# A change to a kernel

A Trainium2 kernel in raw Bass. Each change is traced through the code before it is run; then its result is given, and at the end why.

## The inputs

From the reference program:

~~~python
kernel_name = 'mk_flamingo_gated_d4_seqx_r8_4550b6'
~~~

The reference program's inputs, by name, type and shape:

~~~text
x: float32 [64, 64, 128]
ctx_1024: float32 [64, 64, 128]
fside_Bx16xSxS2_0: float32 [64, 16, 64, 64]
fside_SxS2_0: float32 [64, 64]
mask_Bx1xSxS2_ik1: int32 [64, 1, 64, 64]
mask_BxS2_bf0: bool [64, 64]
g_xattn: float32 [4]
g_ffn: float32 [4]
L0_xattn_Wq: float32 [128, 128]
L0_xattn_bq: float32 [128]
L0_xattn_Wk: float32 [128, 128]
L0_xattn_bk: float32 [128]
L0_xattn_Wv: float32 [128, 128]
L0_xattn_bv: float32 [128]
L0_xattn_Wo: float32 [128, 128]
L0_xattn_bo: float32 [128]
L0_ffn_Wg: float32 [128, 16]
L0_ffn_w1: float32 [16, 128, 512]
L0_ffn_w2: float32 [16, 512, 128]
L1_xattn_Wq: float32 [128, 128]
L1_xattn_bq: float32 [128]
L1_xattn_Wk: float32 [128, 128]
L1_xattn_bk: float32 [128]
L1_xattn_Wv: float32 [128, 128]
L1_xattn_bv: float32 [128]
L1_xattn_Wo: float32 [128, 128]
L1_xattn_bo: float32 [128]
L1_ffn_W_fc: float32 [512, 128]
L1_ffn_ln_w: float32 [512]
L1_ffn_ln_b: float32 [512]
L1_ffn_W_proj: float32 [128, 512]
L2_xattn_W: float32 [128, 128]
L2_xattn_b: float32 [128]
L2_ffn_gate_w: float32 [128, 8]
L2_ffn_gate_b: float32 [8]
L2_ffn_w1: float32 [8, 128, 512]
L2_ffn_b1: float32 [8, 512]
L2_ffn_w2: float32 [8, 512, 128]
L2_ffn_b2: float32 [8, 128]
L2_ffn_ln_g: float32 [128]
L2_ffn_ln_b: float32 [128]
L3_xattn_Wq: float32 [128, 512]
L3_xattn_Wkv: float32 [128, 1024]
L3_xattn_null_kv: float32 [2, 64]
L3_xattn_ln_q_g: float32 [512]
L3_xattn_ln_q_b: float32 [512]
L3_xattn_ln_out_g: float32 [512]
L3_xattn_ln_out_b: float32 [512]
L3_xattn_Wout: float32 [512, 128]
L3_ffn_Wr: float32 [128, 8]
L3_ffn_W1: float32 [8, 128, 512]
L3_ffn_W3: float32 [8, 128, 512]
L3_ffn_W2: float32 [8, 512, 128]
~~~

## The kernel

This version passes the check below. Parts that the changes do not touch are left out, as marked.

~~~python
from contextlib import ExitStack
import concourse.bass as bass
from concourse import mybir
F32 = mybir.dt.float32
BF16 = mybir.dt.bfloat16
I32 = mybir.dt.int32
U32 = mybir.dt.uint32
U8 = mybir.dt.uint8
ALU = mybir.AluOpType
ACT = mybir.ActivationFunctionType
AX = mybir.AxisListType
P = 128
B, S, D = 64, 64, 128
T = B * S
NT = T // P
H16, DH = 16, 8
HALF = H16 // 2
LN_EPS = 1e-5
# ... lines 19 to 24 stand in the diff
ROOT_GUESS = float(0x5F3759DF)
ROOT_STEPS = 3
class Core:
    def __init__(self, nc, ctx):
        self.nc, self.ctx = nc, ctx
        sb = self.sb
        self.x = sb("x", [P, NT, D])
        self.bn = sb("bn", [P, NT, 6])
        self.mean = sb("mean", [P, NT])
        self.rstd = sb("rstd", [P, NT])
        self.nmr = sb("nmr", [P, NT])
        self.ctxT = sb("ctxT", [P, T])
        self.ident = sb("ident", [P, P])
# ... lines 38 to 44 stand in the diff
        return self.ctx.enter_context(self.nc.sbuf_tensor(name, shape, dt))
class Phase:
    def __init__(self, nc, name):
        self.nc, self.name, self.ctx, self.sems = nc, name, ExitStack(), []
# ... lines 49 to 55 left out
    def sb(self, name, shape, dt=F32):
        return self.ctx.enter_context(self.nc.sbuf_tensor(f"{self.name}_{name}", shape, dt))
    def ps(self, name, shape, dt=F32):
        return self.ctx.enter_context(self.nc.psum_tensor(f"{self.name}_{name}", shape, dt))
    def sem(self, name):
        self.sems.append(self.nc.alloc_semaphore(f"{self.name}_{name}"))
        return self.sems[-1]
def reused(eng, sem, value):
    if not isinstance(value, int) or value > 0:
        eng.wait_ge(sem, value)
def flat(ap):
    return ap.rearrange("b s d -> (b s) d")
def setup(nc, core, x_dram, ctx_dram, g_xattn, g_ffn):
    G = 4
    with Phase(nc, "setup") as ph:
        g_raw = ph.sb("g_raw", [P, 8])
        raw = ph.sb("raw", [P, 2, G, D])
        turned = [ph.ps(f"turned{k}", [P, G * P]) for k in range(2)]
        x_in, g_in, ctx_in = ph.sem("x_in"), ph.sem("g_in"), [ph.sem("ctx_in0"), ph.sem("ctx_in1")]
        filled, ident_done = ph.sem("filled"), ph.sem("ident_done")
        turned_ready, ctxT_done = ph.sem("turned_ready"), ph.sem("ctxT_done")
        summed, gates_done = ph.sem("summed"), ph.sem("gates_done")
# ... lines 78 to 120 left out
def statistics(nc, ph, core, name=""):
    gap = ph.sb(f"{name}gap", [P, NT])
    spread = ph.sb(f"{name}spread", [P, NT])
    veps = ph.sb(f"{name}veps", [P, NT])
    y = ph.sb(f"{name}y", [P, NT])
    yy = ph.sb(f"{name}yy", [P, NT])
    stepped, nmr_ready = ph.sem(f"{name}stepped"), ph.sem(f"{name}nmr_ready")
    def on_vector(dve):
        V = nc.vector
        even, odd = core.bn[:, :, 1], core.bn[:, :, 4]
        V.tensor_tensor(gap[:, :], even, odd, ALU.subtract).then_inc(stepped, 1)
        V.tensor_tensor(spread[:, :], core.bn[:, :, 2], core.bn[:, :, 5], ALU.add).then_inc(stepped, 1)
        V.tensor_tensor(core.mean[:, :], even, odd, ALU.add).then_inc(stepped, 1)
        dve.wait_ge(stepped, 3)
        V.scalar_tensor_tensor(out=gap[:, :], in0=gap[:, :], scalar=0.25, in1=gap[:, :], op0=ALU.mult, op1=ALU.mult).then_inc(stepped, 1)
        V.tensor_scalar(spread[:, :], spread[:, :], 1.0 / D, LN_EPS, ALU.mult, ALU.add).then_inc(stepped, 1)
        V.tensor_scalar(core.mean[:, :], core.mean[:, :], 0.5, None, ALU.mult).then_inc(stepped, 1)
        dve.wait_ge(stepped, 6)
        V.tensor_tensor(veps[:, :], spread[:, :], gap[:, :], ALU.add).then_inc(stepped, 1)
        dve.wait_ge(stepped, 7)
        V.tensor_scalar(y[:, :].bitcast(I32), veps[:, :].bitcast(I32), -0.5, ROOT_GUESS, ALU.mult, ALU.add).then_inc(stepped, 1)
        dve.wait_ge(stepped, 8)
        for k in range(ROOT_STEPS):
            out = core.rstd if k == ROOT_STEPS - 1 else y
            V.tensor_tensor(yy[:, :], y[:, :], y[:, :], ALU.mult).then_inc(stepped, 1)
            dve.wait_ge(stepped, 9 + 3 * k)
            V.scalar_tensor_tensor(out=yy[:, :], in0=yy[:, :], scalar=-0.5, in1=veps[:, :], op0=ALU.mult, op1=ALU.mult).then_inc(stepped, 1)
            dve.wait_ge(stepped, 10 + 3 * k)
            V.scalar_tensor_tensor(out=out[:, :], in0=yy[:, :], scalar=1.5, in1=y[:, :], op0=ALU.add, op1=ALU.mult).then_inc(stepped, 1)
            dve.wait_ge(stepped, 11 + 3 * k)
        V.scalar_tensor_tensor(out=core.nmr[:, :], in0=core.mean[:, :], scalar=-1.0, in1=core.rstd[:, :], op0=ALU.mult, op1=ALU.mult
                               ).then_inc(nmr_ready, 1)
        dve.wait_ge(nmr_ready, 1)
    return on_vector, nmr_ready
def attention16(nc, core, name, gate, w_dram, b_dram, neg_steps, side=None, fills=()):
    G = 4
    HG = H16 // G
    R = P // G
# ... lines 159 to 161 left out
        bias = ph.sb("bias", [P, 3])
# ... lines 163 to 166 left out
        xn = ph.sb("xn", [P, 2, D])
# ... lines 168 to 184 left out
        ps_x, ps_q, ps_k, ps_v = ps_a[:, 0:P], ps_a[:, 0:P], ps_a[:, P:2 * P], ps_a[:, 2 * P:4 * P]
        ps_o, ps_oT, ps_y = ps_b[:, 0:18 * HALF], ps_b[:, 2 * P:3 * P], ps_b[:, 3 * P:4 * P]
        scored = ps_s[:, :, 0:HG * S]
        side_buf = ph.sb("side", [P, SIDE, G, HG * S]) if side is not None else None
# ... lines 189 to 278 left out
                nc.tensor.transpose(ps_x, xn[:, t % 2, :], core.ident[:, :]).then_inc(s["xnT_ps"], 1)
# ... lines 280 to 383 left out
            def turned(t):
                if not is_tile(t):
                    return
                for k in range(2):
                    act.wait_ge(s["pT_ps"], 2 * t + k + 1)
                    reused(act, s["o_ps"], t)
                    nc.scalar.copy(pT[:, 4 * k:4 * k + 4, :], ps_t[:, 4 * k:4 * k + 4, :]).then_inc(s["pT_ready"], 1)
# ... lines 391 to 483 left out
def build(nc, a, out, stop):
    with ExitStack() as ctx:
        core = Core(nc, ctx)
        setup(nc, core, a["x"], a["ctx_1024"], a["g_xattn"], a["g_ffn"])
        def neg_of_mask(ph, neg, ready):
            raw = ph.sb("mask_raw", [P, NT, S], I32)
            mask_in = ph.sem("mask_in")
# ... lines 491 to 493 left out
            def vector(dve):
                dve.wait_ge(mask_in, 16)
                nc.vector.tensor_scalar(neg[:, :, :], raw[:, :, :], 0.0, MASKED, ALU.is_equal, ALU.mult).then_inc(ready, 1)
                dve.wait_ge(ready, 1)
            return dma, vector
        attention16(nc, core, "l0a", 0, [a[f"L0_xattn_W{c}"] for c in "qkvo"], [a[f"L0_xattn_b{c}"] for c in "qkvo"],
                    neg_of_mask, fills=[core.tables[k] for k in (("l0", "in"), ("l0", "out"), ("l3", "in"), ("l3", "out"))])
# ... lines 501 to 503 left out
class Routing:
    def __init__(self, ph, core, layer, top, experts):
        self.top, self.experts = top, experts
        self.rows_in, self.rows_out = core.tables[layer, "in"], core.tables[layer, "out"]
# ... lines 508 to 513 stand in the diff
    with Phase(nc, name) as ph:
        wg = ph.sb("wg", [P, E])
        bg = ph.sb("bg", [P, E])
        xT = ph.sb("xT", [P, 2, G * P])
        xn_all = ph.sb("xn_all", [P, NT, ROW])
        token_i = ph.sb("token_i", [P, NT], I32)
        lg = ph.sb("lg", [P, NT, E])
        tmp = ph.sb("tmp", [P, NT, E])
        picks = [ph.sb(f"pick{k}", [P, NT, E]) for k in range(top)]
        member = ph.sb("member", [P, NT, E])
        pos = ph.sb("pos", [P, NT, E])
        scan = [ph.sb(f"scan{k}", [P, NT, E]) for k in range(2)]
        best = ph.sb("best", [P, top, NT])
# ... lines 527 to 530 left out
        iota = ph.sb("iota", [P, E])
        before = ph.sb("before", [P, P])
        ones = ph.sb("ones", [P, P])
        total = ph.sb("total", [P, NT])
        ps_x = [ph.ps(f"ps_x{k}", [P, G * P]) for k in range(2)]
        ps_l = ph.ps("ps_l", [P, 512])
        ps_before = ph.ps("ps_before", [P, 512])
        ps_total = ph.ps("ps_total", [P, 512])
        NC = MAX_SLOTS // CHUNK
        if cap is None:
            starts_i = ph.sb("starts_i", [P, NC], I32)
            starts = ph.sb("starts", [P, NC])
            more = ph.sb("more", [P, E, NC])
# ... lines 544 to 547 left out
        step_sem = ph.sem("step")
# ... lines 549 to 552 left out
            sp.dma_start(wg[:, :], wg_dram).then_inc(sems["wg_in"], 16)
            if bg_dram is not None:
                sp.dma_start(bg[:, :], bg_dram.rearrange("(a n) -> a n", a=1).broadcast_to([P, E])).then_inc(sems["wg_in"], 16)
        @block.gpsimd
        def _(pool):
            pool.memset(ones[:, :], 1.0).then_inc(sems["filled"], 1)
            pool.iota(iota_i[:, :], [[1, E]], base=0, channel_multiplier=0).then_inc(sems["filled"], 1)
            if cap is None:
                pool.iota(starts_i[:, :], [[CHUNK, NC]], base=0, channel_multiplier=0).then_inc(sems["filled"], 1)
            pool.iota(token_i[:, :], [[P, NT]], base=0, channel_multiplier=1).then_inc(sems["filled"], 1)
            pool.memset(xn_all[:, :, D + 1:ROW], 0.0).then_inc(sems["filled"], 1)
            pool.wait_ge(sems["filled"], 5 if cap is None else 4)
            pool.tensor_copy(xn_all[:, :, D], token_i[:, :]).then_inc(sems["targets"], 1)
            pool.affine_select(out=before[:, :], in_=ones[:, :], compare_op=ALU.is_ge, fill=0.0, base=-1,
                               pattern=[[1, P]], channel_multiplier=-1).then_inc(sems["consts"], 1)
            pool.tensor_copy(iota[:, :], iota_i[:, :]).then_inc(sems["consts"], 1)
            if cap is None:
                pool.tensor_copy(starts[:, :], starts_i[:, :]).then_inc(sems["consts"], 1)
            for k in range(top):
                if k > 0:
                    pool.wait_ge(sems["scattered"], 16 * NT * k)
# ... lines 574 to 576 left out
                pool.wait_ge(sems["slots_ready"], k + 1)
# ... lines 578 to 581 left out
                    ).then_inc(sems["scattered"], 16)
            pool.wait_ge(sems["scattered"], 16 * NT * top)
        @block.tensor
        def _(pe):
            def turn(c):
                pe.wait_ge(sems["xn_ready"], G * (c + 1))
                reused(pe, sems["xT_ready"], c - 1)
                for g in range(G):
                    last = nc.tensor.transpose(ps_x[c % 2][:, g * P:(g + 1) * P], xn_all[:, c * G + g, 0:D], core.ident[:, :])
                last.then_inc(sems["xT_ps"], 1)
            def logits(c):
                pe.wait_ge(sems["xT_ready"], c + 1)
                for g in range(G):
                    t = c * G + g
                    last = nc.tensor.matmul(ps_l[:, t * E:(t + 1) * E], xT[:, c % 2, g * P:(g + 1) * P], wg[:, :], start=True, stop=True)
                last.then_inc(sems["l_ps"], 1)
            pe.wait_ge(sems["wg_in"], 16 if bg_dram is None else 32)
# ... lines 599 to 603 left out
            pe.wait_ge(sems["consts"], 2)
            pe.wait_ge(sems["member_ready"], 1)
# ... lines 606 to 622 left out
            dve.wait_ge(sems["wg_in"], 16 if bg_dram is None else 32)
# ... lines 624 to 627 left out
                                            core.rstd[:, bass.ts(t, 1)], ALU.subtract, ALU.mult).then_inc(sems["xn_ready"], 1)
# ... lines 629 to 637 left out
            dve.wait_ge(sems["consts"], 3 if cap is None else 2)
# ... lines 639 to 643 left out
            def over_experts(ap):
                return ap.unsqueeze(2).broadcast_to([P, NT, E])
            def over_tokens(ap):
                return ap.unsqueeze(1).broadcast_to([P, NT, E])
# ... lines 648 to 666 left out
                V.tensor_copy(member[:, :, :], picks[0][:, :, :]).then_inc(sems["member_ready"], 1)
                step(V.tensor_scalar(r.weight[:, 0, :], total[:, :], core.gates[:, gate:gate + 1], None, ALU.mult))
            else:
                V.tensor_tensor(member[:, :, :], picks[0][:, :, :], picks[1][:, :, :], ALU.add).then_inc(sems["member_ready"], 1)
# ... lines 671 to 724 left out
                V.tensor_copy(r.slot[:, k, :], choice_slot[:, :]).then_inc(sems["slots_ready"], 1)
                dve.wait_ge(sems["slots_ready"], k + 1)
def experts(nc, core, name, r, sets, inner, w1_dram, w2_dram, act_func, w3_dram=None, b1_dram=None, b2_dram=None, dynamic=False):
    F = w1_dram.shape[2]
    FC = F // P
    A = CHUNK // P
    BUFS = 4 if inner == 1 else 2
    STEP = BUFS * inner
    ROWS = 4 if STEP % 4 == 0 else 5
    with Phase(nc, name) as ph:
# ... lines 735 to 739 left out
        rows = ph.sb("rows", [P, ROWS, A, ROW])
        target = ph.sb("target", [P, 2, A], U32)
        xT = ph.sb("xT", [P, 2, CHUNK])
# ... lines 743 to 745 left out
        ps_x = ph.ps("ps_x", [P, CHUNK])
# ... lines 747 to 749 left out
        rows_in = [ph.sem(f"rows_in{k}") for k in range(ROWS)]
# ... lines 751 to 755 left out
        in_tiles = r.rows_in.rearrange("(n a p) d -> n p a d", p=P, a=A)
# ... lines 757 to 772 left out
        def _(sp):
            def load_set(u, k):
# ... lines 775 to 777 left out
                if dynamic:
                    at = r.chunk_expert[0:1, e:e + 1] if isinstance(e, int) else r.chunk_expert[0:1, bass.ts(e, 1)]
                    e = sp.value_load(at, min_val=0, max_val=r.experts - 1)
                sp.dma_start(w1[:, k, :], w1_dram[e, :, :]).then_inc(w_in[k], 16)
                if w3 is not None:
                    sp.dma_start(w3[:, k, :], w3_dram[e, :, :]).then_inc(w_in[k], 16)
                if b1 is not None:
                    sp.dma_start(b1[:, k, :], b1_dram[e, :, :]).then_inc(w_in[k], 16)
                if b2 is not None:
                    sp.dma_start(b2[:, k, :], b2_dram[e, :, :].broadcast_to([P, D])).then_inc(w_in[k], 16)
                sp.dma_start(w2[:, k, :, :], w2_tiles[e, :, :, :]).then_inc(w_in[k], 16)
            def one(u, c):
# ... lines 790 to 797 stand in the diff
            def turn(u, c):
                pe.wait_ge(rows_in[c % ROWS], u * (16 * (STEP // ROWS)) + 16 * (c // ROWS + 1))
                reused(pe, xT_ready, u * STEP + c)
                for a in range(A):
                    last = nc.tensor.transpose(ps_x[:, a * P:(a + 1) * P], rows[:, c % ROWS, a, 0:D], core.ident[:, :])
                last.then_inc(xT_ps, 1)
# ... lines 804 to 893 left out
def combine(nc, core, name, r, norm=None, gate=None):
    top = r.top
    GROUP = 8
# ... lines 897 to 902 left out
        added, summed = ph.sem("added"), ph.sem("summed")
# ... lines 904 to 969 left out
def ternary_ffn(nc, core, name, gate, wfcT_dram, wprojT_dram, ln_w, ln_b):
    F = wfcT_dram.shape[1]
    FC = F // P
    with Phase(nc, name) as ph:
        wfc = ph.sb("wfc", [P, F])
        wproj = ph.sb("wproj", [P, FC, D])
        pos = ph.sb("pos", [P, F])
# ... lines 977 to 985 left out
        ones = ph.sb("ones", [P, P])
        half = ph.sb("half", [P, 1])
        xn = ph.sb("xn", [P, 2, D])
# ... lines 989 to 992 left out
        bn = ph.sb("bn", [P, 2, 6])
# ... lines 994 to 996 left out
        ps_x = [ph.ps(f"ps_x{k}", [P, P]) for k in range(2)]
# ... lines 998 to 1050 left out
                nc.tensor.transpose(ps_x[k][:, :], xn[:, k, :], core.ident[:, :]).then_inc(s["xnT_ps"], 1)
# ... lines 1052 to 1100 left out
        def _(dve):
# ... lines 1102 to 1125 left out
            def normalise(t, k):
                reused(dve, s["xnT_ps"], t - 1)
                V.tensor_scalar(xn[:, k, :], core.x[:, t, :], core.mean[:, bass.ts(t, 1)], core.rstd[:, bass.ts(t, 1)],
                                ALU.subtract, ALU.mult).then_inc(s["xn_ready"], 1)
            @for_tile
            def variance(t, k):
# ... lines 1132 to 1135 left out
                V.bn_aggr(mv[:, k, :], bn[:, k, :]).then_inc(s["mv_ready"], 1)
                dve.wait_ge(s["mv_ready"], t + 1)
                V.tensor_scalar(ve[:, k, :], mv[:, k, 1:2], LN_EPS, None, ALU.add).then_inc(s["ve_ready"], 1)
            @for_tile
            def inner(t, k):
                dve.wait_ge(s["rs_ready"], t + 1)
                reused(dve, s["hT_ps"], t - 1)
                V.tensor_scalar(hn[:, k, :], h[:, k, :], mv[:, k, 0:1], rs[:, k, :], ALU.subtract, ALU.mult).then_inc(s["hn_ready"], 1)
            @for_tile
            def residual(t, k):
                dve.wait_ge(s["y_ps"], t + 1)
                V.scalar_tensor_tensor(out=core.x[:, t, :], in0=ps_y[k][:, :], scalar=core.gates[:, gate:gate + 1],
# ... lines 1148 to 1150 left out
                V.bn_stats(core.bn[:, t, :], core.x[:, t, :]).then_inc(s["summed"], 1)
            def step(t, k):
                inner(t + 1, 1 - k)
                normalise(t + 3, 1 - k)
# ... lines 1155 to 1161 stand in the diff
    with Phase(nc, name) as ph:
        wT = ph.sb("wT", [P, D])
        b = ph.sb("b", [P, 1])
        pad = ph.sb("pad", [P, 2, NT, S], U8)
        neg = ph.sb("neg", [P, NT, P])
# ... lines 1167 to 1173 stand in the diff
        nmx = ph.sb("nmx", [P, G])
        p = ph.sb("p", [P, G, P])
        den = ph.sb("den", [P, 2, G])
        rg = ph.sb("rg", [P, G])
# ... lines 1178 to 1183 stand in the diff
        root_on_vector, nmr_ready = statistics(nc, ph, core)
        block = ph.ctx.enter_context(nc.Block())
        def is_step(c):
            return 0 <= c < NSTEP
        @block.sync
        def _(sp):
            sp.dma_start(wT[:, :], wT_dram).then_inc(s["w_in"], 16)
            sp.dma_start(b[:, :], b_dram.rearrange("(r a) -> r a", a=1)).then_inc(s["w_in"], 16)
            src = pad_dram.rearrange("(a b) k -> a (b k)", a=1)
            sp.dma_start(pad[:, :, :, :].rearrange("p b n k -> p (b n k)"), src.broadcast_to([P, NT * P])).then_inc(s["pad_in"], 16)
            ctx_tiles = flat(ctx_dram).rearrange("(n p) d -> p n d", p=P)
# ... lines 1195 to 1200 stand in the diff
            pool.wait_ge(s["filled"], 1)
            for k in range(2):
# ... lines 1203 to 1214 stand in the diff
            def project_context(c):
                if not is_step(c):
# ... lines 1217 to 1219 left out
            def turn_x(c):
                if not is_step(c):
                    return
# ... lines 1223 to 1229 stand in the diff
                    return
# ... lines 1231 to 1233 left out
            def scores(c):
# ... lines 1235 to 1239 left out
                for g in range(G):
                    at = slice(g * P, (g + 1) * P)
# ... lines 1242 to 1251 left out
            def values(c):
                if not is_step(c):
                    return
                pe.wait_ge(cx_in[c * CX // NSTEP], 16)
                pe.wait_ge(s["pT_ready"], c + 1)
                reused(pe, s["x_ready"], c * G)
                for g in range(G):
# ... lines 1259 to 1271 stand in the diff
            act.wait_ge(s["w_in"], 32)
            def turned_x(c):
                if not is_step(c):
                    return
                act.wait_ge(s["xnT_ps"], c + 1)
                reused(act, s["p_ps"], c)
                nc.scalar.copy(xnT[:, :], ps_x[:, :]).then_inc(s["xnT_ready"], 1)
            def projected(c):
# ... lines 1280 to 1283 left out
                nc.scalar.activation(xp[:, c % 2, :], ps_p[:, :], ACT.Relu, bias=b[:, :]).then_inc(s["xp_ready"], 1)
            def exponent(c):
# ... lines 1286 to 1290 left out
                for g in range(G):
                    nc.scalar.activation(p[:, g, :], s1[:, g, :], ACT.Exp, bias=nmx[:, g:g + 1], accum_out=den[:, c % 2, g:g + 1]
                                         ).then_inc(s["p_ready"], 1)
            def turned(c):
                if not is_step(c):
                    return
# ... lines 1297 to 1307 stand in the diff
            root_on_vector(dve)
            def context(c):
# ... lines 1310 to 1323 left out
            def softmax(c):
# ... lines 1325 to 1331 left out
                V.tensor_reduce(nmx[:, :], s1[:, :, :], AX.X, ALU.max, negate=True).then_inc(s["max_ready"], 1)
            def residual(c):
# ... lines 1334 to 1336 left out
                V.reciprocal(rg[:, :], den[:, c % 2, :]).then_inc(s["den_ready"], 1)
                dve.wait_ge(s["den_ready"], c + 1)
                V.tensor_scalar(rgate[:, :], rg[:, :], core.gates[:, gate:gate + 1], None, ALU.mult).then_inc(s["rg_ready"], 1)
# ... lines 1340 to 1344 left out
                                           in1=core.x[:, t, :], op0=ALU.mult, op1=ALU.add).then_inc(s["x_ready"], 1)
                for g in range(G):
# ... lines 1347 to 1358 stand in the diff
    I = H * HD
    J = I // P
    E1 = HD + 1
    with Phase(nc, name) as ph:
# ... lines 1363 to 1374 left out
        ones = ph.sb("ones", [P, P])
# ... lines 1376 to 1380 left out
        xn = ph.sb("xn", [P, 3, D])
# ... lines 1382 to 1414 left out
        ps_x, ps_y, ps_m = ps_q[:, 0:P], ps_ym[:, 0:D], ps_ym[:, D:2 * D]
# ... lines 1416 to 1430 left out
            def load(dst, src):
                sp.dma_start(dst, src).then_inc(s["w_in"], 16)
# ... lines 1433 to 1531 left out
                nc.tensor.transpose(ps_x, xn[:, t % 3, :], core.ident[:, :]).then_inc(s["xnT_ps"], 1)
# ... lines 1533 to 1829 left out
def build_rest(nc, core, a, stop):
# ... lines 1831 to 1837 left out
    def neg_of_side(ph, neg, ready):
        pad = ph.sb("pad", [P, NT, S], U8)
        side = ph.sb("side_mask", [P, S])
        neg_in = ph.sem("neg_in")
        halved = ph.sem("halved")
        def dma(sp):
            for b in range(2):
                rows = slice(64 * b, 64 * b + 64)
                sp.dma_start(pad[rows, :, :].rearrange("p n k -> p (n k)"), a["mask_BxS2_bf0"][b:b + 1, :].broadcast_to([64, NT * S])
                             ).then_inc(neg_in, 16)
                sp.dma_start(side[rows, :], a["fside_SxS2_0"]).then_inc(neg_in, 16)
        def vector(dve):
            dve.wait_ge(neg_in, 64)
            nc.vector.tensor_scalar(side[:, :], side[:, :], 0.5, None, ALU.mult).then_inc(halved, 1)
            dve.wait_ge(halved, 1)
            nc.vector.scalar_tensor_tensor(out=neg[:, :, :], in0=pad[:, :, :], scalar=MASKED / 2,
                                           in1=side[:, :].unsqueeze(1).broadcast_to([P, NT, S]),
                                           op0=ALU.mult, op1=ALU.add).then_inc(ready, 1)
# ... lines 1856 to 1873 stand in the diff
    if stop <= 6:
        return
# ... lines 1876 to 1879 left out
    with Phase(nc, "l3f") as ph:
        r = Routing(ph, core, "l3", 2, 8)
# ... lines 1882 to 1920 left out
~~~

## The check

Each version is built for the chip and then run in the instruction-level simulator with its race detector on. The run must end, and the outputs must be finite and agree with the reference within bounds. A version can fail by a data race, a semaphore race, a deadlock, NaN or inf, wrong values, a read of memory that it has not written, or a refusal by the build. The simulator fills memory that was never written with NaN and refuses most reads of bytes that still belong to an earlier tile.

## Change 1, to the kernel above

~~~diff
--- before.py
+++ after.py
@@ -19,6 +19,7 @@
 UNROLL = 8
 CHUNK = 256
 MAX_SLOTS = 40 * CHUNK
+L2_STRIDE = T + CHUNK
 ROW = D + 4
 NOWHERE = 2.0 ** 20
 MASKED = -(2.0 ** 100)
@@ -38,7 +39,7 @@
         self.ones = sb("ones", [1, P])
         self.gates = sb("gates", [P, 8])
         self.tables = {}
-        for layer, slots, top in (("l0", T, 1), ("l2", MAX_SLOTS, 2), ("l3", MAX_SLOTS, 2)):
+        for layer, slots, top in (("l0", T, 1), ("l2", 8 * L2_STRIDE + CHUNK, 2), ("l3", MAX_SLOTS, 2)):
             self.tables[layer, "in"] = nc.dram_tensor(f"{layer}_rows_in", (slots, ROW), F32).ap()
             self.tables[layer, "out"] = nc.dram_tensor(f"{layer}_rows_out", (top * T, D), F32).ap()
     def sb(self, name, shape, dt=F32):
@@ -508,6 +509,282 @@
         self.slot = ph.sb("slot", [P, top, NT], U32)
         self.weight = ph.sb("weight", [P, top, NT])
         self.chunk_expert = ph.sb("chunk_expert", [1, MAX_SLOTS // CHUNK], I32)
+        self.chunk_base = ph.sb("chunk_base", [1, MAX_SLOTS // CHUNK], I32)
+        self.tail = ph.sb("tail", [1, experts], I32)
+class Router:
+    QUAD = 4
+    def __init__(self, nc, ph, core, r, wg_dram, stride, bg_dram=None, cap=None, clamp=None):
+        self.nc, self.core, self.r = nc, core, r
+        self.wg_dram, self.bg_dram, self.stride, self.cap, self.clamp = wg_dram, bg_dram, stride, cap, clamp
+        E, top, Q = r.experts, r.top, self.QUAD
+        sb = lambda name, shape, dt=F32: ph.sb(f"rt_{name}", shape, dt)
+        self.wg, self.bg = sb("wg", [P, E]), sb("bg", [P, E])
+        self.rows = sb("rows", [P, NT, top, ROW])
+        self.token_i = sb("token_i", [P, NT, top], I32)
+        self.base_i, self.base = sb("base_i", [P, E], I32), sb("base", [P, E])
+        self.order_i, self.order = sb("order_i", [P, E], I32), sb("order", [P, E])
+        self.before, self.ones = sb("before", [P, P]), sb("ones", [P, P])
+        self.small = [sb(f"small{k}", [P, Q]) for k in range(6)]
+        self.rstd, self.nmr = sb("rstd", [P, NT]), sb("nmr", [P, NT])
+        self.xT = sb("xT", [P, Q * P])
+        self.lg, self.lg2 = sb("lg", [P, NT, E]), sb("lg2", [P, Q, E])
+        self.eq = sb("eq", [P, Q, E])
+        self.best, self.at = sb("best", [P, top, NT]), sb("at", [P, Q])
+        self.picks = sb("picks", [P, 2, top, Q, E])
+        self.member = sb("member", [P, 2, Q, E])
+        self.seen, self.quad_sum = sb("seen", [P, 2, E]), sb("quad_sum", [P, E])
+        self.spot, self.chosen, self.spot_of = sb("spot", [P, Q, E]), sb("chosen", [P, top, Q, E]), sb("spot_of", [P, top, Q])
+        self.over = sb("over", [P, Q, E])
+        self.wsum = sb("wsum", [P, NT])
+        if cap is None:
+            NC = MAX_SLOTS // CHUNK
+            self.starts_i, self.starts = sb("starts_i", [P, NC], I32), sb("starts", [P, NC])
+            self.count, self.used, self.ends = sb("count", [P, E]), sb("used", [P, E]), [sb(f"ends{k}", [P, E]) for k in range(2)]
+            self.more, self.line = sb("more", [P, E, NC]), sb("line", [P, NC])
+            self.fill = sb("fill", [P, CHUNK // P, ROW])
+        names = ("wg_in consts ids_ready step rows_ready turned_ps turned_ready lg_ps lg_read member_ready seen_ready pos_ps pos_read "
+                 "slots_ready scattered stats_ready gap_ready exp_ready total_ps tail_ready filled tails_filled").split()
+        self.s = {n: ph.sem(f"rt_{n}") for n in names}
+        self.steps = 0
+    def is_quad(self, q):
+        return 0 <= q < NT // self.QUAD
+    def tiles(self, q):
+        return slice(q * self.QUAD, (q + 1) * self.QUAD)
+    def over_experts(self, ap):
+        return ap.unsqueeze(2).broadcast_to([P, self.QUAD, self.r.experts])
+    def over_tokens(self, ap):
+        return ap.unsqueeze(1).broadcast_to([P, self.QUAD, self.r.experts])
+    def load(self, sp):
+        sp.dma_start(self.wg[:, :], self.wg_dram).then_inc(self.s["wg_in"], 16)
+        if self.bg_dram is not None:
+            sp.dma_start(self.bg[:, :], self.bg_dram.rearrange("(a n) -> a n", a=1).broadcast_to([P, self.r.experts])
+                         ).then_inc(self.s["wg_in"], 16)
+    def prepare(self, pool):
+        s, E, top = self.s, self.r.experts, self.r.top
+        pool.memset(self.ones[:, :], 1.0).then_inc(s["consts"], 1)
+        pool.iota(self.order_i[:, :], [[1, E]], base=-E, channel_multiplier=0).then_inc(s["consts"], 1)
+        pool.iota(self.base_i[:, :], [[self.stride, E]], base=0, channel_multiplier=0).then_inc(s["consts"], 1)
+        pool.iota(self.token_i[:, :, :], [[P, NT], [T, top]], base=0, channel_multiplier=1).then_inc(s["consts"], 1)
+        pool.memset(self.rows[:, :, :, D + 1:ROW], 0.0).then_inc(s["ids_ready"], 1)
+        pool.memset(self.seen[:, 0, :], 0.0).then_inc(s["seen_ready"], 1)
+        if self.cap is None:
+            pool.iota(self.starts_i[:, :], [[CHUNK, MAX_SLOTS // CHUNK]], base=0, channel_multiplier=0).then_inc(s["filled"], 1)
+        pool.wait_ge(s["consts"], 4)
+        pool.affine_select(out=self.before[:, :], in_=self.ones[:, :], compare_op=ALU.is_ge, fill=0.0, base=-1,
+                           pattern=[[1, P]], channel_multiplier=-1).then_inc(s["consts"], 1)
+        pool.tensor_copy(self.order[:, :], self.order_i[:, :]).then_inc(s["consts"], 1)
+        pool.tensor_copy(self.base[:, :], self.base_i[:, :]).then_inc(s["consts"], 1)
+        if self.cap is None:
+            pool.memset(self.fill[:, :, 0:D], 0.0).then_inc(s["filled"], 1)
+            pool.memset(self.fill[:, :, D:ROW], NOWHERE).then_inc(s["filled"], 1)
+            pool.wait_ge(s["filled"], 3)
+            pool.tensor_copy(self.starts[:, :], self.starts_i[:, :]).then_inc(s["filled"], 1)
+        pool.tensor_copy(self.rows[:, :, :, D], self.token_i[:, :, :]).then_inc(s["ids_ready"], 1)
+    def _step(self, eng, ins):
+        self.steps += 1
+        ins.then_inc(self.s["step"], 1)
+        eng.wait_ge(self.s["step"], self.steps)
+    def statistics(self, dve, q, summed):
+        if not self.is_quad(q):
+            return
+        V, core, at = self.nc.vector, self.core, self.tiles(q)
+        gap, spread, mean, veps, y, yy = (ap[:, :] for ap in self.small)
+        dve.wait_ge(summed, (q + 1) * self.QUAD)
+        even, odd = core.bn[:, at, 1], core.bn[:, at, 4]
+        V.tensor_tensor(gap, even, odd, ALU.subtract).then_inc(self.s["step"], 1)
+        V.tensor_tensor(spread, core.bn[:, at, 2], core.bn[:, at, 5], ALU.add).then_inc(self.s["step"], 1)
+        self.steps += 2
+        self._step(dve, V.tensor_tensor(mean, even, odd, ALU.add))
+        V.scalar_tensor_tensor(out=gap, in0=gap, scalar=0.25, in1=gap, op0=ALU.mult, op1=ALU.mult).then_inc(self.s["step"], 1)
+        self.steps += 1
+        self._step(dve, V.tensor_scalar(spread, spread, 1.0 / D, LN_EPS, ALU.mult, ALU.add))
+        self._step(dve, V.tensor_tensor(veps, spread, gap, ALU.add))
+        self._step(dve, V.tensor_scalar(y.bitcast(I32), veps.bitcast(I32), -0.5, ROOT_GUESS, ALU.mult, ALU.add))
+        for k in range(ROOT_STEPS):
+            out = self.rstd[:, at] if k == ROOT_STEPS - 1 else y
+            self._step(dve, V.tensor_tensor(yy, y, y, ALU.mult))
+            self._step(dve, V.scalar_tensor_tensor(out=yy, in0=yy, scalar=-0.5, in1=veps, op0=ALU.mult, op1=ALU.mult))
+            self._step(dve, V.scalar_tensor_tensor(out=out, in0=yy, scalar=1.5, in1=y, op0=ALU.add, op1=ALU.mult))
+        V.scalar_tensor_tensor(out=self.nmr[:, at], in0=mean, scalar=-0.5, in1=self.rstd[:, at], op0=ALU.mult, op1=ALU.mult
+                               ).then_inc(self.s["stats_ready"], 1)
+    def normalise(self, act, q):
+        if not self.is_quad(q):
+            return
+        act.wait_ge(self.s["stats_ready"], q + 1)
+        top = self.r.top
+        for t in range(q * self.QUAD, (q + 1) * self.QUAD):
+            self.nc.scalar.activation(self.rows[:, t, :, 0:D], self.core.x[:, t, :].unsqueeze(1).broadcast_to([P, top, D]), ACT.Identity,
+                                      scale=self.rstd[:, t:t + 1], bias=self.nmr[:, t:t + 1]).then_inc(self.s["rows_ready"], 1)
+    def turn(self, pe, q, ps):
+        if not self.is_quad(q):
+            return
+        pe.wait_ge(self.s["rows_ready"], (q + 1) * self.QUAD)
+        reused(pe, self.s["turned_ready"], q)
+        for g in range(self.QUAD):
+            last = self.nc.tensor.transpose(ps[:, g * P:(g + 1) * P], self.rows[:, q * self.QUAD + g, 0, 0:D], self.core.ident[:, :])
+        last.then_inc(self.s["turned_ps"], 1)
+    def turned(self, act, q, ps):
+        if not self.is_quad(q):
+            return
+        act.wait_ge(self.s["turned_ps"], q + 1)
+        reused(act, self.s["lg_ps"], q)
+        self.nc.scalar.copy(self.xT[:, :], ps[:, 0:self.QUAD * P]).then_inc(self.s["turned_ready"], 1)
+    def logits(self, pe, q, ps):
+        if not self.is_quad(q):
+            return
+        E = self.r.experts
+        pe.wait_ge(self.s["wg_in"], 16 if self.bg_dram is None else 32)
+        pe.wait_ge(self.s["turned_ready"], q + 1)
+        reused(pe, self.s["lg_read"], q)
+        reused(pe, self.s["pos_read"], q)
+        for g in range(self.QUAD):
+            last = self.nc.tensor.matmul(ps[:, g * E:(g + 1) * E], self.xT[:, g * P:(g + 1) * P], self.wg[:, :], start=True, stop=True)
+        last.then_inc(self.s["lg_ps"], 1)
+    def choose(self, dve, q, ps):
+        if not self.is_quad(q):
+            return
+        V, E, at, s = self.nc.vector, self.r.experts, self.tiles(q), self.s
+        dve.wait_ge(s["lg_ps"], q + 1)
+        src = ps[:, 0:self.QUAD * E].rearrange("p (t e) -> p t e", e=E)
+        lg = self.lg[:, at, :]
+        if q == 0:
+            dve.wait_ge(s["wg_in"], 16 if self.bg_dram is None else 32)
+            dve.wait_ge(s["consts"], 7)
+        if self.bg_dram is not None:
+            read = V.tensor_tensor(lg, src, self.over_tokens(self.bg[:, :]), ALU.add)
+        elif self.clamp is not None:
+            read = V.tensor_scalar(lg, src, self.clamp, -self.clamp, ALU.min, ALU.max)
+        else:
+            read = V.tensor_copy(lg, src)
+        read.then_inc(s["lg_read"], 1)
+        dve.wait_ge(s["lg_read"], q + 1)
+        for k in range(self.r.top):
+            best, pick = self.best[:, k, at], self.picks[:, q % 2, k, :, :]
+            self._step(dve, V.tensor_reduce(best, lg, AX.X, ALU.max))
+            self._step(dve, V.tensor_tensor(self.eq[:, :, :], lg, self.over_experts(best), ALU.is_equal))
+            self._step(dve, V.tensor_tensor(self.eq[:, :, :], self.eq[:, :, :], self.over_tokens(self.order[:, :]), ALU.mult))
+            self._step(dve, V.tensor_reduce(self.at[:, :], self.eq[:, :, :], AX.X, ALU.min))
+            self._step(dve, V.tensor_tensor(pick, self.over_tokens(self.order[:, :]), self.over_experts(self.at[:, :]), ALU.is_equal))
+            if k + 1 < self.r.top:
+                self._step(dve, V.scalar_tensor_tensor(out=self.lg2[:, :, :], in0=pick, scalar=MASKED, in1=lg, op0=ALU.mult, op1=ALU.add))
+                lg = self.lg2[:, :, :]
+        reused(dve, s["pos_ps"], q - 1)
+        member = self.member[:, q % 2, :, :]
+        if self.r.top == 1:
+            V.tensor_copy(member, self.picks[:, q % 2, 0, :, :]).then_inc(s["member_ready"], 1)
+        else:
+            V.tensor_tensor(member, self.picks[:, q % 2, 0, :, :], self.picks[:, q % 2, 1, :, :], ALU.add).then_inc(s["member_ready"], 1)
+    def positions(self, pe, q, ps):
+        if not self.is_quad(q):
+            return
+        E, Q, s = self.r.experts, self.QUAD, self.s
+        member = self.member[:, q % 2, :, :]
+        pe.wait_ge(s["consts"], 7)
+        pe.wait_ge(s["member_ready"], q + 1)
+        reused(pe, s["pos_read"], q)
+        out = ps[:, 0:Q * E].rearrange("p (t e) -> p t e", e=E)
+        self.nc.tensor.matmul(out, self.before[:, :], member, start=True, stop=False)
+        for j in range(Q - 1):
+            self.nc.tensor.matmul(out[:, j + 1:Q, :], self.ones[:, :], member[:, j:j + 1, :].broadcast_to([P, Q - 1 - j, E]),
+                                  start=False, stop=False)
+        pe.wait_ge(s["seen_ready"], q + 1)
+        self.nc.tensor.matmul(out, self.ones[:, :], self.seen[:, q % 2, :].unsqueeze(1).broadcast_to([P, Q, E]),
+                              start=False, stop=True).then_inc(s["pos_ps"], 1)
+    def slots(self, dve, q, ps):
+        if not self.is_quad(q):
+            return
+        V, E, Q, at, s = self.nc.vector, self.r.experts, self.QUAD, self.tiles(q), self.s
+        member = self.member[:, q % 2, :, :]
+        dve.wait_ge(s["member_ready"], q + 1)
+        self._step(dve, V.tensor_reduce(self.quad_sum[:, :], member.rearrange("p t e -> p e t"), AX.X, ALU.add))
+        dve.wait_ge(s["seen_ready"], q + 1)
+        V.tensor_tensor(self.seen[:, (q + 1) % 2, :], self.seen[:, q % 2, :], self.quad_sum[:, :], ALU.add).then_inc(s["seen_ready"], 1)
+        dve.wait_ge(s["pos_ps"], q + 1)
+        pos = ps[:, 0:Q * E].rearrange("p (t e) -> p t e", e=E)
+        if self.cap is not None:
+            self._step(dve, V.tensor_scalar(self.over[:, :, :], pos, float(self.cap), NOWHERE, ALU.is_ge, ALU.mult))
+        V.tensor_tensor(self.spot[:, :, :], pos, self.over_tokens(self.base[:, :]), ALU.add).then_inc(s["pos_read"], 1)
+        dve.wait_ge(s["pos_read"], q + 1)
+        if self.cap is not None:
+            self._step(dve, V.tensor_tensor(self.spot[:, :, :], self.spot[:, :, :], self.over[:, :, :], ALU.add))
+        top = self.r.top
+        self._step(dve, V.tensor_tensor(self.chosen[:, :, :, :], self.picks[:, q % 2, :, :, :],
+                                        self.spot[:, :, :].unsqueeze(1).broadcast_to([P, top, Q, E]), ALU.mult))
+        self._step(dve, V.tensor_reduce(self.spot_of[:, :, :], self.chosen[:, :, :, :], AX.X, ALU.add))
+        V.tensor_copy(self.r.slot[:, :, at], self.spot_of[:, :, :]).then_inc(s["slots_ready"], 1)
+        dve.wait_ge(s["slots_ready"], q + 1)
+    def scatter(self, pool, q):
+        if not self.is_quad(q):
+            return
+        r, s = self.r, self.s
+        pool.wait_ge(s["ids_ready"], 2)
+        pool.wait_ge(s["rows_ready"], (q + 1) * self.QUAD)
+        pool.wait_ge(s["slots_ready"], q + 1)
+        for k in range(r.top):
+            for t in range(q * self.QUAD, (q + 1) * self.QUAD):
+                pool.indirect_dma_start(
+                    out=r.rows_in, out_offset=bass.IndirectOffsetOnAxis(ap=r.slot[:, k, t:t + 1], axis=0),
+                    in_=self.rows[:, t, k, :], in_offset=None, bounds_check=r.rows_in.shape[0] - 1, oob_is_err=False
+                ).then_inc(s["scattered"], 16)
+    def scattered(self, pool):
+        pool.wait_ge(self.s["scattered"], 16 * NT * self.r.top)
+    def totals(self, pe, ps):
+        pe.wait_ge(self.s["seen_ready"], NT // self.QUAD + 1)
+        pe.wait_ge(self.s["pos_read"], NT // self.QUAD)
+        self.nc.tensor.matmul(ps[:, 0:self.r.experts], self.ones[:, :], self.seen[:, 0, :], start=True, stop=True
+                              ).then_inc(self.s["total_ps"], 1)
+    def allot(self, dve, ps):
+        V, E, NC, s, r = self.nc.vector, self.r.experts, MAX_SLOTS // CHUNK, self.s, self.r
+        def over_chunks(ap):
+            return ap.unsqueeze(2).broadcast_to([P, E, NC])
+        def of_chunks(ap):
+            return ap.unsqueeze(1).broadcast_to([P, E, NC])
+        dve.wait_ge(s["total_ps"], 1)
+        dve.wait_ge(s["filled"], 4)
+        self._step(dve, V.tensor_copy(self.count[:, :], ps[:, 0:E]))
+        V.tensor_tensor(r.tail[:, :], self.count[0:1, :], self.base[0:1, :], ALU.add).then_inc(s["tail_ready"], 1)
+        self._step(dve, V.tensor_tensor(self.more[:, :, :], over_chunks(self.count[:, :]), of_chunks(self.starts[:, :]), ALU.is_gt))
+        self._step(dve, V.tensor_reduce(self.used[:, :], self.more[:, :, :], AX.X, ALU.add))
+        self._step(dve, V.tensor_scalar(self.used[:, :], self.used[:, :], float(CHUNK), None, ALU.mult))
+        src, k, width = self.used, 0, 1
+        while width < E:
+            dst = self.ends[k]
+            self._step(dve, V.tensor_copy(dst[:, 0:width], src[:, 0:width]))
+            self._step(dve, V.tensor_tensor(dst[:, width:E], src[:, width:E], src[:, 0:E - width], ALU.add))
+            src, k, width = dst, 1 - k, 2 * width
+        self._step(dve, V.tensor_tensor(self.more[:, :, :], of_chunks(self.starts[:, :]), over_chunks(src[:, :]), ALU.is_ge))
+        self._step(dve, V.tensor_reduce(self.line[:, :], self.more[:, :, :].rearrange("p e c -> p c e"), AX.X, ALU.add))
+        self._step(dve, V.tensor_scalar(self.line[:, :], self.line[:, :], float(E - 1), None, ALU.min))
+        self._step(dve, V.tensor_copy(r.chunk_expert[:, :], self.line[0:1, :]))
+        self._step(dve, V.tensor_scalar(self.used[:, :], self.used[:, :], -1.0, float(self.stride), ALU.mult, ALU.add))
+        self._step(dve, V.tensor_tensor(self.more[:, :, :], self.more[:, :, :], over_chunks(self.used[:, :]), ALU.mult))
+        self._step(dve, V.tensor_reduce(self.line[:, :], self.more[:, :, :].rearrange("p e c -> p c e"), AX.X, ALU.add))
+        self._step(dve, V.tensor_tensor(self.line[:, :], self.line[:, :], self.starts[:, :], ALU.add))
+        self._step(dve, V.tensor_scalar(self.line[:, :], self.line[:, :], float(E * self.stride), None, ALU.min))
+        self._step(dve, V.tensor_copy(r.chunk_base[:, :], self.line[0:1, :]))
+    def fill_tails(self, sp):
+        r, s, E = self.r, self.s, self.r.experts
+        sp.wait_ge(s["filled"], 4)
+        sp.dma_start(r.rows_in[E * self.stride:E * self.stride + CHUNK, :].rearrange("(p a) d -> p a d", p=P), self.fill[:, :, :]
+                     ).then_inc(s["tails_filled"], 16)
+        sp.wait_ge(s["tail_ready"], 1)
+        for e in range(E):
+            at = sp.value_load(r.tail[0:1, e:e + 1], min_val=e * self.stride, max_val=e * self.stride + T)
+            sp.dma_start(r.rows_in[bass.ds(at, CHUNK), :].rearrange("(p a) d -> p a d", p=P), self.fill[:, :, :]).then_inc(s["tails_filled"], 16)
+        sp.wait_ge(s["tails_filled"], 16 * (E + 1))
+    def exponents(self, act, temp):
+        act.wait_ge(self.s["gap_ready"], 1)
+        self.nc.scalar.activation(self.wsum[:, :], self.wsum[:, :], ACT.Exp, scale=1.0 / temp).then_inc(self.s["exp_ready"], 1)
+    def gaps(self, dve):
+        self.nc.vector.tensor_tensor(self.wsum[:, :], self.best[:, 1, :], self.best[:, 0, :], ALU.subtract).then_inc(self.s["gap_ready"], 1)
+    def weights(self, dve, sum_eps, gate):
+        V, w = self.nc.vector, self.r.weight
+        dve.wait_ge(self.s["exp_ready"], 1)
+        self._step(dve, V.tensor_scalar(w[:, 0, :], self.wsum[:, :], 1.0, sum_eps, ALU.add, ALU.add))
+        self._step(dve, V.reciprocal(w[:, 0, :], w[:, 0, :]))
+        if gate is not None:
+            self._step(dve, V.tensor_scalar(w[:, 0, :], w[:, 0, :], self.core.gates[:, gate:gate + 1], None, ALU.mult))
+        self._step(dve, V.tensor_tensor(w[:, 1, :], self.wsum[:, :], w[:, 0, :], ALU.mult))
 def route(nc, core, name, r, gate, wg_dram, cap, bg_dram=None, temp=1.0, sum_eps=0.0, clamp=None):
     E, top = r.experts, r.top
     G = 4
@@ -790,8 +1067,14 @@
                 if c % inner == 0:
                     load_set(u, c // inner)
                 q = u * STEP + c
+                if dynamic:
+                    at = r.chunk_base[0:1, q:q + 1] if isinstance(q, int) else r.chunk_base[0:1, bass.ts(q, 1)]
+                    first = sp.value_load(at, min_val=0, max_val=r.rows_in.shape[0] - CHUNK)
+                    tile = r.rows_in[bass.ds(first, CHUNK), :].rearrange("(a p) d -> p a d", p=P)
+                else:
+                    tile = in_tiles[q, :, :, :]
                 reused(sp, target_ready, q - ROWS + 1)
-                sp.dma_start(rows[:, c % ROWS, :, :], in_tiles[q, :, :, :]).then_inc(rows_in[c % ROWS], 16)
+                sp.dma_start(rows[:, c % ROWS, :, :], tile).then_inc(rows_in[c % ROWS], 16)
             run(sp, one)
         @block.tensor
         def _(pe):
@@ -1155,7 +1438,7 @@
                 residual(t - 1, 1 - k)
                 variance(t + 2, k)
             steps(dve, step)
-def attention1(nc, core, name, gate, wT_dram, b_dram, ctx_dram, pad_dram):
+def attention1(nc, core, name, gate, wT_dram, b_dram, ctx_dram, pad_dram, r, gate_w, gate_b, temp):
     G = 4
     NSTEP = NT // G
     CX = 4
@@ -1167,7 +1450,7 @@
         across = ph.sb("across", [P, P])
         yp = ph.sb("yp", [P, 2, G * P])
         cx = ph.sb("cx", [P, NT, D])
-        xn = ph.sb("xn", [P, 2, G, D])
+        xn = ph.sb("xn", [P, NT, D])
         xnT = ph.sb("xnT", [P, G * P])
         xp = ph.sb("xp", [P, 2, G * P])
         s1 = ph.sb("s1", [P, G, P])
@@ -1178,6 +1461,8 @@
         rgate = ph.sb("rgate", [P, G])
         pT = ph.sb("pT", [P, G * P])
         ps_c, ps_x, ps_p, ps_s, ps_t, ps_o = (ph.ps(n, [P, G * P]) for n in ("ps_c", "ps_x", "ps_p", "ps_s", "ps_t", "ps_o"))
+        ps_r, ps_l = ph.ps("ps_r", [P, G * P]), ph.ps("ps_l", [P, 512])
+        router = Router(nc, ph, core, r, gate_w, L2_STRIDE, bg_dram=gate_b)
         s = {n: ph.sem(n) for n in ("w_in pad_in filled across_ready neg_ready c_ps yp_ready xn_ready xnT_ps xnT_ready p_ps "
                                     "xp_ready s_ps s1_ready max_ready p_ready pT_ps pT_ready o_ps den_ready rg_ready x_ready summed").split()}
         cx_in = [ph.sem(f"cx_in{k}") for k in range(CX)]
@@ -1195,6 +1480,8 @@
             for k in range(CX):
                 part = slice(k * NT // CX, (k + 1) * NT // CX)
                 sp.dma_start(cx[:, part, :], ctx_tiles[:, part, :]).then_inc(cx_in[k], 16)
+            router.load(sp)
+            router.fill_tails(sp)
         @block.gpsimd
         def _(pool):
             pool.memset(across[:, :], 0.0).then_inc(s["filled"], 1)
@@ -1203,12 +1490,14 @@
                 pool.memset(across[64 * k:64 * k + 64, 64 * (1 - k):64 * (1 - k) + 64], MASKED).then_inc(s["across_ready"], 1)
             pool.wait_ge(s["across_ready"], 2)
             pool.wait_ge(nmr_ready, 1)
-            for c in range(NSTEP):
-                reused(pool, s["xnT_ps"], c - 1)
-                for g in range(G):
-                    t = c * G + g
-                    pool.tensor_scalar(xn[:, c % 2, g, :], core.x[:, t, :], core.mean[:, t:t + 1], core.rstd[:, t:t + 1],
-                                       ALU.subtract, ALU.mult).then_inc(s["xn_ready"], 1)
+            for t in range(NT):
+                pool.tensor_scalar(xn[:, t, :], core.x[:, t, :], core.mean[:, t:t + 1], core.rstd[:, t:t + 1],
+                                   ALU.subtract, ALU.mult).then_inc(s["xn_ready"], 1)
+                if t == 2 * G - 1:
+                    router.prepare(pool)
+            for q in range(NSTEP):
+                router.scatter(pool, q)
+            router.scattered(pool)
         @block.tensor
         def _(pe):
             pe.wait_ge(s["w_in"], 32)
@@ -1223,7 +1512,7 @@
                 pe.wait_ge(s["xn_ready"], c * G + G)
                 reused(pe, s["xnT_ready"], c)
                 for g in range(G):
-                    last = nc.tensor.transpose(ps_x[:, g * P:(g + 1) * P], xn[:, c % 2, g, :], core.ident[:, :])
+                    last = nc.tensor.transpose(ps_x[:, g * P:(g + 1) * P], xn[:, c * G + g, :], core.ident[:, :])
                 last.then_inc(s["xnT_ps"], 1)
             def project(c):
                 if not is_step(c):
@@ -1259,13 +1548,17 @@
                     at = slice(g * P, (g + 1) * P)
                     last = nc.tensor.matmul(ps_o[:, at], pT[:, at], cx[:, c * G + g, :], start=True, stop=True)
                 last.then_inc(s["o_ps"], 1)
-            for i in range(-3, NSTEP):
+            for i in range(-3, NSTEP + 3):
                 scores(i + 1)
                 project_context(i + 3)
                 turn_p(i)
                 turn_x(i + 2)
+                router.positions(pe, i - 3, ps_l[:, 256:512])
                 values(i)
                 project(i + 2)
+                router.logits(pe, i - 2, ps_l)
+                router.turn(pe, i - 1, ps_r)
+            router.totals(pe, ps_l[:, 256:512])
         @block.scalar
         def _(act):
             nc.scalar.preload_act_table(ACT.Exp)
@@ -1297,11 +1590,14 @@
                 act.wait_ge(s["pT_ps"], c + 1)
                 reused(act, s["o_ps"], c)
                 nc.scalar.copy(pT[:, :], ps_t[:, :]).then_inc(s["pT_ready"], 1)
-            for i in range(-3, NSTEP):
+            for i in range(-3, NSTEP + 2):
                 turned(i)
                 turned_x(i + 2)
                 exponent(i + 1)
                 projected(i + 2)
+                router.turned(act, i - 2, ps_r)
+                router.normalise(act, i - 1)
+            router.exponents(act, temp)
         @block.vector
         def _(dve):
             V = nc.vector
@@ -1347,12 +1643,18 @@
                     t = c * G + g
                     dve.wait_ge(s["x_ready"], t + 1)
                     V.bn_stats(core.bn[:, t, :], core.x[:, t, :]).then_inc(s["summed"], 1)
-            for i in range(-3, NSTEP):
+            for i in range(-3, NSTEP + 3):
                 softmax(i + 1)
                 context(i + 3)
                 if i == -2:
                     masks()
+                router.slots(dve, i - 3, ps_l[:, 256:512])
                 residual(i)
+                router.statistics(dve, i, s["summed"])
+                router.choose(dve, i - 2, ps_l)
+            router.gaps(dve)
+            router.allot(dve, ps_l[:, 256:512])
+            router.weights(dve, 0.0, None)
 def linear_attention(nc, core, name, gate, wq_dram, wkv_dram, null_kv, lnq_g, lnq_b, lno_g, lno_b, wout_dram):
     HD = 64
     H = 8
@@ -1856,18 +2158,18 @@
             dve.wait_ge(ready, 1)
         return dma, vector
     attention16(nc, core, "l1a", 1, [a[f"L1_xattn_W{c}"] for c in "qkvo"], [a[f"L1_xattn_b{c}"] for c in "qkvo"],
-                neg_of_side, side=a["fside_Bx16xSxS2_0"], fills=[core.tables["l2", "in"]])
+                neg_of_side, side=a["fside_Bx16xSxS2_0"])
     if stop <= 3:
         return
     ternary_ffn(nc, core, "l1f", 5, a["L1_ffn_W_fc"], a["L1_ffn_W_proj"], a["L1_ffn_ln_w"], a["L1_ffn_ln_b"])
     if stop <= 4:
         return
-    attention1(nc, core, "l2a", 2, a["L2_xattn_W"], a["L2_xattn_b"], a["ctx_1024"], a["mask_BxS2_bf0"])
-    if stop <= 5:
-        return
     with Phase(nc, "l2f") as ph:
         r = Routing(ph, core, "l2", 2, 8)
-        route(nc, core, "l2r", r, None, a["L2_ffn_gate_w"], cap=None, bg_dram=a["L2_ffn_gate_b"], temp=0.9)
+        attention1(nc, core, "l2a", 2, a["L2_xattn_W"], a["L2_xattn_b"], a["ctx_1024"], a["mask_BxS2_bf0"],
+                   r, a["L2_ffn_gate_w"], a["L2_ffn_gate_b"], 0.9)
+        if stop <= 5:
+            return
         experts(nc, core, "l2e", r, MAX_SLOTS // CHUNK, 1, a["L2_ffn_w1"], a["L2_ffn_w2"], ACT.Gelu,
                 b1_dram=a["L2_ffn_b1"], b2_dram=a["L2_ffn_b2"], dynamic=True)
         combine(nc, core, "l2c", r, norm=(a["L2_ffn_ln_g"], a["L2_ffn_ln_b"]), gate=6)
~~~

### Trace

**Step 1. Hunks in order.**
- Constants: `L2_STRIDE` = 4096 + 256 = 4352.
- `Core.tables`: l2 "in" grows to 8·4352 + 256 = 35072 rows.
- `Routing`: adds `chunk_base` [1,40] and `tail` [1, experts], both I32. New class `Router` adds 22 semaphores and its buffers.
- `experts`: with `dynamic`, the row tile address comes from `chunk_base`.
- `attention1`: `xn` becomes [P,NT,D]; banks `ps_r`, `ps_l` are added; router calls go on all five engines, loops lengthen, the pool's `xnT_ps` wait goes.
- `build_rest`: `fills` of l2 "in" is removed, `route` is replaced, attention1 moves inside phase l2f.

**Step 2. Space.** PSUM: six [P,512] fp32 tensors plus two are 8 banks of 2 KiB, exactly the 8 per partition. SBUF: `rows` is 32·2·132·4 = 33792 B and `xn` grows 12288 B. With `core.x`, `ctxT`, `cx` and `neg` at 16384 B each, the printed sum stays well below 208 KiB.

**Step 3. The removed pool wait.** `xn` had two buffers guarded by `reused(pool, s["xnT_ps"], c - 1)`. Each t now has its own slice, written once, so nothing is reused. Could `residual` write `core.x` before the pool reads it? `residual(c)` needs `o_ps`, which descends from `xn_ready` c·4+4. Closed.

**Step 4. Sharing of bank `ps_l`.** Logits use columns 0–31, positions 256–287. As the Trainium skill's PSUM page states, a PE write and a DVE access to one bank and quadrant collide even on disjoint columns.
- PE order: logits(q) at i=q+2; positions(q), then logits(q+1), at i=q+3.
- positions(q) waits `member_ready` q+1, which follows `choose`'s PSUM read and its wait on `lg_read` q+1.
- logits(q+1) waits `lg_read` q+1 and `pos_read` q+1; the second is on the only PSUM read of `slots(q)`, since `cap` is None.
- `totals` waits `pos_read` 8.

No PE write overlaps a DVE read.

**Step 5. Written bits.** positions(q) starts with `start=True` over 32 columns, then adds ones×member[j] to tiles j+1..3 for j=0,1,2, then ones×seen. The only interruption is a wait, with no other matmul between, so no clear breaks the group.

**Step 6. `seen`.** Pool's memset gives `seen_ready` = 1. slots(0) waits 1, writes seen[1], giving 2; slots(7) waits 8, writes seen[0], giving 9; `totals` waits 9 and reads seen[0]. Could pool's and DVE's increments swap? DVE waits for 1 before its first. slots(q) overwrites seen[(q+1)%2], last read by positions(q-1), whose `pos_ps` q was waited in slots(q-1). Both orders hold.

**Step 7. Double buffers.** `member[q%2]` is rewritten in choose(q) after `pos_ps` q-1, so positions(q-2) is over. `picks[q%2]` was last read in slots(q-2), with a step wait. `xT` is rewritten after `lg_ps` q; `ps_r` after `turned_ready` q.

**Step 8. Deadlock, middle trip i=4.** PE: scores(5), project_context(7), turn_p(4), turn_x(6), positions(1), values(4), project(6), logits(2), turn(3).
- positions(1) needs choose(1), DVE trip 3, which needs logits(1), PE trip 3.
- logits(2) needs router.turned(2), ACT trip 4, after projected(6), which needs project(6), earlier on PE. It also needs slots(1), DVE trip 4, after positions(1).
- turn(3) needs normalise(3), ACT trip 4, from statistics(3), DVE trip 3.

First trips: i=-3..0 skip router work except statistics(0). Last trips: PE and DVE reach i=10 (positions 7, slots 7); ACT reaches i=9 (turned 7), with normalise(7) at 8. The guards of `scores`, `softmax`, `residual` and `turn_p` are left out. No cycle appears.

**Step 9. Pool constants.** `consts`: four increments, wait 4, then three, giving 7, the value awaited. `filled`: 1+2, wait 3, then 4. `ids_ready` reaches 2 before scatter. Columns D..ROW come from pool and 0:D from ACT, so bytes are disjoint. Token id is p+128t+4096k, the row wanted in a 2T output.

**Step 10. Statistics and choice.** `mean` holds even+odd, and `nmr` multiplies by -0.5·rstd: correct. `_step` counts: two ungated, then one gated waits for all three. statistics(q) waits `summed` 4(q+1). `order` is -8..-1; min of eq·order picks the first tied expert. Masked `lg2` gives the second. Overwrites on DVE with no wait of their own (`quad_sum`, `mean`) come after the reader and after DVE waits on later DVE increments.

**Step 11. Operand shapes.** `chosen` = picks × spot is [P,2,4,8], three free dims, within the 3-D pattern of `s3s3d3_tt`. PSUM operands of DVE instructions are one at a time; Pool touches no PSUM. `slot` values below 35072 are exact in fp32.

**Step 12. Slots, tails and bases.** Expert e uses rows 4352e to 4352e+count-1; its tail covers 256 more, ending at most at 4352(e+1). Tail DMAs and scatters run together; do they overlap? No address is shared, and the spare block 34816–35071 is separate. Chunks read at most count+255 rows of an expert, all written. With `ends` inclusive in ends[0] (widths 1,2,4), `used` survives. Base = start + Σ finished (4352 − used) = 4352e + (start − previous end). Past the end it is clamped to 34816 = 35072−256, the `max_val`. Chunk total is at most 32+8 = 40.

**Step 13. Completion.** SP waits 16·9 on `tails_filled`, each DMA adding 16; pool waits 16·32·2 = 1024. The Trainium skill's DMA page says only the full count means landed; both waits ask for it. `tail` is read after `tail_ready`. `experts` then reads in a later phase; the Phase exit is left out.

**Step 14. Who writes `chunk_base` for other layers?** Only `allot` writes it. A dynamic l3 fed by `route` would read unwritten bytes. The l3 call is left out; `ROWS = 5` exists for inner 5, and 8·5·256 = MAX_SLOTS fits a static capacity of 1280. That points to static l3, though no printed line proves it.

**Step 15. Weights.** best1−best0, exp with 1/0.9, w0 = 1/(1+e), w1 = e·w0; `gap_ready` and `exp_ready` order both engines. `core.mean`/`core.rstd` are no longer refreshed before `combine`, whose body is left out; its use of them cannot be seen.

**Step 16. Weighing.** No fault follows from the printed lines. The riskiest access is the tail DMA beside the unordered scatters, closed by the tail's start at 4352e+count with stride T+CHUNK; next is the shared bank, closed by `reused(pe, self.s["pos_read"], q)`. Residual risk lies in hidden lines and in register-addressed slices. The forecast is a pass.

Verdict before the run: it passes the check (chance of passing: 77 in 100).

### Result

The version passed the check. It also gave the right result on a Trainium2 chip.

## Why change 1 passed

A near version failed with a data race:

~~~text
PsumBankConflict: PSUM bank conflict (core 0): PE WRITE(l2a_ps_l) and the earlier DVE READ(l2a_ps_l) both use PSUM bank 7, partitions 0-31, and nothing orders them: the earlier instruction is DVE instruction #1137 and engine PE is only synchronized with DVE instructions through #1133.
Prior Instruction I-11305 : DVE TensorTensor wait:S[l2a_rt_pos_ps]>=1 out=[dt.float32@l2a_rt_spot_set:[[32, 128], [1, 32]]] in=[dt.float32@l2a_ps_l_set+256:[[512, 128], [1, 32]], dt.float32@l2a_rt_base_set:[[8, 128], [0, 4], [1, 8]]] op=AluOpType.add  update:S[l2a_rt_pos_read]++1
[cut]
~~~

From that version to this one:

~~~diff
--- before.py
+++ after.py
@@ -637,4 +637,5 @@
         pe.wait_ge(self.s["turned_ready"], q + 1)
         reused(pe, self.s["lg_read"], q)
+        reused(pe, self.s["pos_read"], q)
         for g in range(self.QUAD):
             last = self.nc.tensor.matmul(ps[:, g * E:(g + 1) * E], self.xT[:, g * P:(g + 1) * P], self.wg[:, :], start=True, stop=True)
@@ -1067,5 +1068,4 @@
                     load_set(u, c // inner)
                 q = u * STEP + c
-                reused(sp, target_ready, q - ROWS + 1)
                 if dynamic:
                     at = r.chunk_base[0:1, q:q + 1] if isinstance(q, int) else r.chunk_base[0:1, bass.ts(q, 1)]
@@ -1074,4 +1074,5 @@
                 else:
                     tile = in_tiles[q, :, :, :]
+                reused(sp, target_ready, q - ROWS + 1)
                 sp.dma_start(rows[:, c % ROWS, :, :], tile).then_inc(rows_in[c % ROWS], 16)
             run(sp, one)
~~~

The easiest place to break was bank `ps_l`. `router.logits(pe, i - 2, ps_l)` writes columns 0–31, while `slots` reads positions from `ps_l[:, 256:512]` in the same 2 KiB bank. The deciding rule is on the Trainium skill's PSUM page and repeated by the message: two engines must not touch one bank and quadrant at once, even at disjoint columns.

In PE trip i = 3, `positions(0)` is followed by `logits(1)`. The wait on `lg_read` ≥ 1 covers only `choose(0)`'s read. The read in `slots(0)` increments `pos_read`, so `reused(pe, self.s["pos_read"], q)` with q = 1 holds the PE until it is over. Without that line, the next wait on `pos_read` is in `positions(1)`, one trip later.

The near version lacked it. Its message names a DVE TensorTensor waiting for `pos_ps` ≥ 1, reading `l2a_ps_l` at +256 and incrementing `pos_read`: `slots(0)`'s add. The PE was synchronized with DVE only through #1133, and the read is #1137. The PE instruction is not named; it is likely a matmul of `logits(1)`.

The reverse direction holds because `positions(q)` waits for `member_ready` q + 1, which follows `choose(q)`'s PSUM read.

The trace in hindsight. Step 4 decided it: it listed the PE order `positions(q)`, then `logits(q+1)`, invoked the whole-bank rule despite disjoint columns, and found the wait for `pos_read` q + 1. Step 16 ranked this access second, behind the tail DMAs. Step 3 on `residual`'s wait, step 8 on the guards, step 13 on the Phase exit and step 15 on `combine` rested on left-out lines; step 14's static l3 was an inference from `ROWS` and 8·5·256 = 10240 = `MAX_SLOTS`. The simulator pass and the correct chip result settle these doubts for this version on the tested inputs, including the register-addressed slices.

To carry over. When two matmul products share a PSUM bank at different columns, check that each PE write into the bank waits for the vector engine's last read of the other product too, not just of its own columns.
